# Reworked the output destination of the DVE row-maximum reduction in the fused attention and FFN kernel (`reduce_bank`, the `mx_ps` banks and the scratch tile)

A Trainium2 kernel in raw Bass, reviewed for correctness before it was run.

## The reference

~~~python
import numpy as np
import jax
import jax.numpy as jnp
def _softmax(x, axis=-1):
    return jax.nn.softmax(x, axis=axis)
def _gelu(x):
    return jax.nn.gelu(x, approximate=True)
def _silu(x):
    return jax.nn.silu(x)
def _sigmoid(x):
    return jax.nn.sigmoid(x)
def _layernorm(x, axis=-1, eps=1e-05):
    m = jnp.mean(x, axis=axis, keepdims=True)
    v = jnp.var(x, axis=axis, keepdims=True)
    return (x - m) / jnp.sqrt(v + eps)
def _scatter_add(tgt, idx, src, axis=0):
    return tgt.at[idx].add(src)
def _segment_sum(src, seg, n):
    return jax.ops.segment_sum(src, seg, n)
kernel_name = 'mk_seq_postln_d1_jaxref_r8_f6368e'
def setup_inputs(seed: int=0):
    np.random.seed(seed)
    _w = jnp.asarray
    def _L0_attn_setup():
        import jax, jax.numpy as jnp
        import numpy as np
        N_HEAD = 16
        N_EMBD = 128
        key = jax.random.key(seed)
        k1, k2 = jax.random.split(key)
        x = jax.random.normal(k1, (2, 256, N_EMBD), dtype=jnp.float32)
        w_qkv = jax.random.normal(k2, (N_EMBD, 3 * N_EMBD), dtype=jnp.float32) * N_EMBD ** (-0.5)
        return {'x': x, 'w_qkv': w_qkv}
    _L0_attn_in = _L0_attn_setup()
    def _L0_ffn_setup():
        import jax, jax.numpy as jnp
        import numpy as np
        DIM = 128
        HIDDEN = 384
        SCALE = 1.0 / 127.0
        def _dequant(w_int, dtype):
            return w_int.astype(dtype) * jnp.asarray(SCALE, dtype)
        key = jax.random.key(seed)
        k_x, k_g, k_u, k_d = jax.random.split(key, 4)
        x = jax.random.normal(k_x, (4, 256, DIM), dtype=jnp.float32)
        w_gate = jax.random.randint(k_g, (HIDDEN, DIM), -127, 128, dtype=jnp.int32)
        w_up = jax.random.randint(k_u, (HIDDEN, DIM), -127, 128, dtype=jnp.int32)
        w_down = jax.random.randint(k_d, (DIM, HIDDEN), -127, 128, dtype=jnp.int32)
        return {'x': x, 'w_gate': w_gate, 'w_up': w_up, 'w_down': w_down}
    _L0_ffn_in = _L0_ffn_setup()
    _d = {'L0_attn_x': _L0_attn_in['x'], 'L0_attn_w_qkv': _L0_attn_in['w_qkv'], 'L0_ffn_w_gate': _L0_ffn_in['w_gate'], 'L0_ffn_w_up': _L0_ffn_in['w_up'], 'L0_ffn_w_down': _L0_ffn_in['w_down']}
    _x0 = _d['L0_attn_x']
    _d['L0_attn_x'] = jax.random.normal(jax.random.fold_in(jax.random.key(seed), 1), (8, 512, 128), dtype=_x0.dtype)
    del _x0
    return _d
def reference(L0_attn_x, L0_attn_w_qkv, L0_ffn_w_gate, L0_ffn_w_up, L0_ffn_w_down):
    def _L0_attn_ref(x, w_qkv):
        import jax, jax.numpy as jnp
        import numpy as np
        N_HEAD = 16
        N_EMBD = 128
        B, T, C = x.shape
        H = N_HEAD
        D = C // H
        qkv = x @ w_qkv
        q, k, v = jnp.split(qkv, 3, axis=2)
        q = q.reshape(B, T, H, D).transpose(0, 2, 1, 3)
        k = k.reshape(B, T, H, D).transpose(0, 2, 1, 3)
        v = v.reshape(B, T, H, D).transpose(0, 2, 1, 3)
        att = jnp.einsum('bhtd,bhsd->bhts', q, k) / np.sqrt(D).astype(np.float32)
        causal = jnp.tril(jnp.ones((T, T), dtype=bool))
        att = jnp.where(causal, att, -jnp.inf)
        att = jax.nn.softmax(att, axis=-1)
        out = jnp.einsum('bhts,bhsd->bhtd', att, v)
        return out.transpose(0, 2, 1, 3).reshape(B, T, C)
    def _L0_ffn_ref(x, w_gate, w_up, w_down):
        import jax, jax.numpy as jnp
        import numpy as np
        DIM = 128
        HIDDEN = 384
        SCALE = 1.0 / 127.0
        def _dequant(w_int, dtype):
            return w_int.astype(dtype) * jnp.asarray(SCALE, dtype)
        wg = _dequant(w_gate, x.dtype)
        wu = _dequant(w_up, x.dtype)
        wd = _dequant(w_down, x.dtype)
        gate = jnp.einsum('bsd,hd->bsh', x, wg)
        up = jnp.einsum('bsd,hd->bsh', x, wu)
        h = jax.nn.silu(gate) * up
        return jnp.einsum('bsh,dh->bsd', h, wd)
    x = L0_attn_x
    x = _layernorm(x + _L0_attn_ref(x, L0_attn_w_qkv), axis=-1)
    x = _layernorm(x + _L0_ffn_ref(x, L0_ffn_w_gate, L0_ffn_w_up, L0_ffn_w_down), axis=-1)
    return x
_drawn_inputs = setup_inputs
def setup_inputs(seed=0):
    import zlib
    import numpy as np
    out = dict(_drawn_inputs(seed))
    spreads = {}
    factors = {}
    for name, (base, spread) in spreads.items():
        noise = np.random.default_rng([zlib.crc32(name.encode()), seed]).standard_normal(out[name].shape)
        drawn = base * np.exp(spread * noise) if base else spread * noise
        out[name] = jnp.asarray(drawn.astype(out[name].dtype))
    for name, factor in factors.items():
        out[name] = (out[name] * factor).astype(out[name].dtype)
    return out
~~~

## The kernel before

This version failed with a data race:

~~~text
RaceCondition: Single-core race (core 0)
WRITE(scrap) without proper synchronization with prior op WRITE(scrap) which is DVE instruction #9, but this WRITE is only synchronized with DVE instructions through #8.
Prior Instruction I-3300 : DVE TENSOR_TENSOR_REDUCE_ADD_MIN out=[dt.bfloat16@scrap_set:[[512, 128], [1, 512]], dt.float32@negmax0_set+7:[[16, 128], [1, 1]]] in=[dt.float32@psum_set+2048:[[4096, 128], [1, 512]], dt.float32@mask_set:[[512, 128], [1, 512]], 300000000000000000000000000000000000000, -1] isa_opcode=174 verify=True op_name=TENSOR_TENSOR_REDUCE_ADD_MIN rd1_en=True subdim=0 shape=CustomDveShape.TTSS imm2=0.0 row=1 perf_max=0 stateful=False 
Current Instruction I-3303 : DVE TENSOR_TENSOR_REDUCE_ADD_MIN out=[dt.bfloat16@scrap_set:[[512, 128], [1, 448]], dt.float32@negmax0_set+6:[[16, 128], [1, 1]]] in=[dt.float32@psum_set+2560:[[4096, 128], [1, 448]], dt.float32@mask_set+64:[[512, 128], [1, 448]], 300000000000000000000000000000000000000, -1] isa_opcode=174 verify=True op_name=TENSOR_TENSOR_REDUCE_ADD_MIN rd1_en=True subdim=0 shape=CustomDveShape.TTSS imm2=0.0 row=1 perf_max=0 stateful=False 
~~~

~~~python
from contextlib import ExitStack
import concourse.bass as bass
from concourse import mybir
F32 = mybir.dt.float32
BF16 = mybir.dt.bfloat16
I32 = mybir.dt.int32
ALU = mybir.AluOpType
ACT = mybir.ActivationFunctionType
AX = mybir.AxisListType
P = 128
B, T, C = 8, 512, 128
H, D = 16, 8
HID = 384
NB = T // P
HG = 4
NG = H // HG
SLOTS = 5
UNITS = 2 * SLOTS
QG = T // 64
MX_BANKS = 9
PARTS = 3
TERMS = PARTS * PARTS
KQ = TERMS * D
KS = KQ + PARTS
NM_DMAS = 16 * PARTS * 2
LAG = 2
VW = 32
MASKED = -3.0e38
SM_SCALE = 1.0 / float(D) ** 0.5
W_SCALE = 1.0 / 127.0
EPS = 1e-5
HC = HID // P
def key_block_place(h, j):
    return ((h, 0), (HG + h, 0), (2 * HG + h // 2, 256 * (h % 2)), (HG + h, 384))[j]
def max_segments(bank):
    pair, n = bank // 4, bank % 4
    if bank == 2 * 4:
        return [(0, 3, 0), (1, 3, 256)]
    return [(pair, 7 - n, 0)] + ([(pair, n - 1, 64 * (8 - n))] if n else [])
def attention_ffn(nc, x, w_qkv, w_gate, w_up, w_down, out):
    ctx = ExitStack()
    with ctx:
        def sb(name, shape, dt):
            return ctx.enter_context(nc.sbuf_tensor(name, shape, dt))
        def sem(name):
            return ctx.enter_context(nc.semaphore(name))
        psum = ctx.enter_context(nc.psum_tensor("psum", [P, 8, 512], F32))
        st_ps = [psum[:, 0:2, :], psum[:, 2:4, :]]
        mx_ps = [psum[:, 4, :], psum[:, 5, :]]
        pv_ps = psum[:, 6, :]
        misc = psum[:, 7, :]
        identf = sb("identf", [P, P], F32)
        identb = sb("identb", [P, P], BF16)
        mask = sb("mask", [P, T], F32)
        scrap = sb("scrap", [P, T], BF16)
        wqkv = sb("wqkv", [P, 3 * C], F32)
        wraw = sb("wraw", [P, 3, HID], I32)
        wdeq = sb("wdeq", [P, 3, HID], F32)
        wT = sb("wT", [P, 3, HID], F32)
        xa = sb("xa", [P, NB, C], F32)
        xT = sb("xT", [P, T], F32)
        res = sb("res", [P, B * NB, C], F32)
        r1 = sb("r1", [P, T], F32)
        parts = sb("parts", [P, 2, PARTS, T], BF16)
        qx = [sb(f"qx{u}", [P, H, T], BF16) for u in range(2)]
        kx = [sb(f"kx{u}", [P, H, T], BF16) for u in range(2)]
        vx = [sb(f"vx{u}", [P, NB, H, VW], F32) for u in range(2)]
        negmax = [sb(f"negmax{u}", [P, HG // 2 * QG], F32) for u in range(2)]
        nm_rest = [sb(f"nm_rest{u}", [P, HG * NB], F32) for u in range(2)]
        nm_parts = sb("nm_parts", [P, P // (HG * NB), HG * NB], BF16)
        nm_T = sb("nm_T", [PARTS * HG * NB, P], BF16)
        pt = [sb(f"pt{u}", [P, UNITS, 512], F32) for u in range(2)]
        oT = sb("oT", [P, T], F32)
        rsum = sb("rsum", [P, NB * HG], F32)
        attn = sb("attn", [P, NB, H, D], F32)
        scr_q = nc.dram_tensor("scr_q", (H * D, TERMS, T), BF16, kind="Internal").ap()
        scr_k = nc.dram_tensor("scr_k", (H * D, TERMS, T), BF16, kind="Internal").ap()
        stats = sb("stats", [P, 2, NB, 6], F32)
        mv = sb("mv", [P, 2, NB, 2], F32)
        veps = sb("veps", [P, 2, NB], F32)
        rstd = sb("rstd", [P, 2, NB], F32)
        minus_half = sb("minus_half", [P, NB], F32)
        x1 = [sb(f"x1_{u}", [P, NB, C], F32) for u in range(2)]
        x1T = [sb(f"x1T{u}", [P, T], F32) for u in range(2)]
        sg = [sb(f"sg{u}", [P, T], F32) for u in range(2)]
        hid = sb("hid", [P, HC, T], F32)
        r2 = sb("r2", [P, NB, C], F32)
        yo = [sb(f"yo{u}", [P, NB, C], F32) for u in range(2)]
        x_in = sem("x_in")
        res_in = sem("res_in")
        w_in = sem("w_in")
        wff_in = sem("wff_in")
        const_made = sem("const_made")
        zeroed = sem("zeroed")
        v_zeroed = sem("v_zeroed")
        pool_gate = sem("pool_gate")
        dve_gate = sem("dve_gate")
        ones_made = sem("ones_made")
        xt_made = sem("xt_made")
        q_made = sem("q_made")
        k_made = sem("k_made")
        v_made = sem("v_made")
        nm_turned = sem("nm_turned")
        o_turned = sem("o_turned")
        xt_copied = sem("xt_copied")
        hi_made = sem("hi_made")
        rest_made = sem("rest_made")
        mid_made = sem("mid_made")
        lo_made = sem("lo_made")
        scr_written = sem("scr_written")
        qk_loaded = [[sem(f"qk_loaded{u}{g}") for g in range(NG)] for u in range(2)]
        v_copied = sem("v_copied")
        mx_full = sem("mx_full")
        mx_reduced = sem("mx_reduced")
        nm_hi = sem("nm_hi")
        nm_rst = sem("nm_rst")
        nm_mid = sem("nm_mid")
        nm_split = sem("nm_split")
        nm_copied = sem("nm_copied")
        nm_loaded = sem("nm_loaded")
        st_full = sem("st_full")
        exp_done = sem("exp_done")
        diag_done = sem("diag_done")
        pv_done = sem("pv_done")
        attn_made = sem("attn_made")
        res_made = sem("res_made")
        out_stored = [sem(f"out_stored{u}") for u in range(2)]
        ot_copied = sem("ot_copied")
        rs_made = sem("rs_made")
        wff_deq = sem("wff_deq")
        wff_turned = sem("wff_turned")
        wff_copied = sem("wff_copied")
        st1_made = sem("st1_made")
        mv1_made = sem("mv1_made")
        ve1_made = sem("ve1_made")
        rstd1_made = sem("rstd1_made")
        x1_made = sem("x1_made")
        x1_turned = sem("x1_turned")
        x1t_copied = sem("x1t_copied")
        gate_full = sem("gate_full")
        up_full = sem("up_full")
        silu_done = sem("silu_done")
        hid_made = sem("hid_made")
        y_full = sem("y_full")
        r2_made = sem("r2_made")
        st2_made = sem("st2_made")
        mv2_made = sem("mv2_made")
        ve2_made = sem("ve2_made")
        rstd2_made = sem("rstd2_made")
        yo_made = sem("yo_made")
        x_v = x.rearrange("b (n p) c -> b p n c", p=P)
        out_v = out.rearrange("b (n p) c -> b p n c", p=P)
        def bodies(eng, body):
            with eng.Fori(0, (B - 2) // 2) as i:
                for u in range(2):
                    body(i, u, True, True)
            body((B - 2) // 2, 0, False, True)
            body((B - 2) // 2, 1, False, False)
        def fills(i, u, n):
            return i + (u + n // NG) // 2 + 1, (u + n // NG) % 2
        def whole_batches(eng, step):
            step(0, 0, True, False)
            with eng.Fori(0, (B - 4) // 2) as i:
                step(2 * i + 1, 1, False, False)
                step(2 * i + 2, 0, False, False)
            step(B - 3, 1, False, False)
            step(B - 2, 0, False, False)
            step(B - 1, 1, False, True)
        block = ctx.enter_context(nc.Block())
        @block.sync
        def _(sp):
            def load_x(b):
                sp.dma_start(xa[:], x_v[bass.ds(b, 1)].rearrange("a p n c -> (a p) n c")).then_inc(x_in, 16)
            def write_parts(b):
                sp.wait_ge(lo_made, 2 * b + 1)
                for t in range(PARTS):
                    sp.dma_start(scr_q[:, t::PARTS, :], parts[:, 0]).then_inc(scr_written, 16)
                sp.wait_ge(lo_made, 2 * b + 2)
                for t in range(PARTS):
                    sp.dma_start(scr_k[:, PARTS * t:PARTS * t + PARTS, :], parts[:, 1]).then_inc(scr_written, 16)
            def read_rows(b, u):
                sp.wait_ge(scr_written, 16 * 2 * PARTS * b + 16 * 2 * PARTS)
                for g in range(NG):
                    for dst, scr in ((qx[u], scr_q), (kx[u], scr_k)):
                        src = scr[g * HG * D:(g + 1) * HG * D].rearrange("(h d) e t -> (d e) h t", h=HG)
                        sp.dma_start(dst[0:KQ, g * HG:(g + 1) * HG, :], src).then_inc(qk_loaded[u][g], 16)
            def load_negmax(m, u, g):
                sp.wait_ge(nm_copied, m + 1)
                for t in range(PARTS):
                    for f in range(2):
                        h = g * HG + 2 * f
                        sp.dma_start(qx[u][KQ + t:KQ + t + 1, h:h + 2, :].rearrange("p e (i q) -> p (e i) q", q=64),
                                     nm_T[t * 2 * QG:(t + 1) * 2 * QG, 64 * f:64 * f + 64]).then_inc(nm_loaded, 16)
            for u in range(2):
                sp.sem_inc(out_stored[u], 16)
            load_x(0)
            sp.dma_start(wqkv[:], w_qkv).then_inc(w_in, 16)
            sp.wait_ge(xt_made, 1)
            load_x(1)
            for n, w in enumerate((w_gate, w_up)):
                sp.dma_start(wraw[:, n, :].rearrange("p (c d) -> p c d", c=HC),
                             w.rearrange("(c p) d -> p c d", p=P)).then_inc(wff_in, 16)
            sp.dma_start(wraw[:, 2, :], w_down).then_inc(wff_in, 16)
            sp.wait_ge(ones_made, 2)
            write_parts(0)
            read_rows(0, 0)
            for g in range(NG):
                sp.wait_ge(qk_loaded[0][g], 32)
            write_parts(1)
            read_rows(1, 1)
            sp.dma_start(res[:], x.rearrange("b (n p) c -> p (b n) c", p=P)).then_inc(res_in, 16)
            load_negmax(0, 0, 0)
            load_negmax(1, 0, 1)
            def body(i, u, prep, more):
                b = 2 * i + u
                if prep:
                    sp.wait_ge(xt_made, b + 2)
                    load_x(b + 2)
                for n in range(NG):
                    if more or n + 2 < NG:
                        load_negmax(NG * b + n + 2, fills(i, u, n + 2)[1], (n + 2) % NG)
                    if n == 2 and prep:
                        for g in range(NG):
                            sp.wait_ge(qk_loaded[1 - u][g], 32 * fills(i, u, NG)[0])
                        write_parts(b + 2)
                if prep:
                    sp.wait_ge(st_full, SLOTS * NG * b + SLOTS * NG)
                    read_rows(b + 2, u)
            bodies(sp, body)
            with sp.Fori(0, B // 2) as i:
                for u in range(2):
                    sp.wait_ge(yo_made, NB * 2 * i + NB * (u + 1))
                    sp.dma_start(out_v[bass.ds(2 * i + u, 1)].rearrange("a p n c -> (a p) n c"),
                                 yo[u][:]).then_inc(out_stored[u], 16)
            for u in range(2):
                sp.wait_ge(out_stored[u], 16 + 16 * (B // 2))
        @block.tensor
        def _(pe):
            free = [None]
            def take_misc(then):
                if free[0] is not None:
                    pe.wait_ge(*free[0])
                free[0] = then
            def transposes4(dst, src):
                for n in range(NB):
                    last = pe.transpose(dst[:, P * n:P * n + P], src[:, P * n:P * n + P], identf[:])
                return last
            def turn_x(b):
                pe.wait_ge(x_in, 16 * b + 16)
                take_misc((xt_copied, b + 1))
                transposes4(misc, xa[:].rearrange("p n c -> p (n c)")).then_inc(xt_made, 1)
            def project_qk(b, n):
                pe.wait_ge(xt_copied, b + 1)
                take_misc((rest_made, 2 * b + n + 1))
                pe.matmul(misc, wqkv[:, C * n:C * n + C], xT[:], start=True, stop=True).then_inc((q_made, k_made)[n], 1)
            def project_v(b):
                pe.wait_ge(xt_copied, b + 1)
                take_misc((v_copied, b + 1))
                for n in range(NB):
                    last = pe.matmul(misc[:, C * n:C * n + C], xT[:, P * n:P * n + P], wqkv[:, 2 * C:3 * C],
                                     start=True, stop=True)
                last.then_inc(v_made, 1)
            def turn_negmax(m):
                pe.wait_ge(nm_split, m + 1)
                take_misc((nm_copied, m + 1))
                pe.transpose(misc[:, 0:P // 2].bitcast(BF16),
                             nm_parts[:].rearrange("p t c -> p (t c)"), identb[:]).then_inc(nm_turned, 1)
            def turn_out(G):
                pe.wait_ge(ot_copied, G + 1)
                take_misc((attn_made, G + 2))
                transposes4(misc, oT[:]).then_inc(o_turned, 1)
            def score_slot(G, u, g, s):
                if s == 0:
                    pe.wait_ge(nm_loaded, NM_DMAS * G + NM_DMAS)
                if not (isinstance(G, int) and G == 0 and s < 2):
                    pe.wait_ge(exp_done, SLOTS * G + s - 1)
                for bank in (2 * s, 2 * s + 1):
                    blocks = [(h, j) for h in range(HG) for j in range(NB) if key_block_place(h, j)[0] == bank]
                    for n, (h, j) in enumerate(blocks):
                        col, width = key_block_place(h, j)[1], T - P * j
                        last = pe.matmul(st_ps[(g * SLOTS + s) % 2][:, bank % 2, col:col + width],
                                         kx[u][0:KS, HG * g + h, P * j:P * j + P],
                                         qx[u][0:KS, HG * g + h, P * j:T], start=(n == 0),
                                         stop=(n == len(blocks) - 1), skip_group_check=True)
                last.then_inc(st_full, 1)
            def max_bank(M, u, g, filled, bank):
                if bank == 0:
                    pe.wait_ge(qk_loaded[u][g], 32 * filled)
                if not (isinstance(M, int) and MX_BANKS * M + bank < 2):
                    pe.wait_ge(mx_reduced, MX_BANKS * M + bank - 1)
                segments = max_segments(bank)
                for n, (pair, i, col) in enumerate(segments):
                    for f in range(2):
                        h, width = HG * g + pair + 2 * f, 64 * (i + 1)
                        last = pe.matmul(mx_ps[(MX_BANKS * g + bank) % 2][64 * f:64 * f + 64, col:col + width],
                                         qx[u][0:KQ, h, 64 * i:64 * i + 64], kx[u][0:KQ, h, 0:width],
                                         start=(n == 0), stop=(n == len(segments) - 1), skip_group_check=True)
                last.then_inc(mx_full, 1)
            def values(G, b, u, g, j):
                if j == 0:
                    pe.wait_ge(v_copied, b + 1)
                    if not (isinstance(G, int) and G == 0):
                        pe.wait_ge(ot_copied, G)
                pe.wait_ge(diag_done, NB * G + (1, 2, 4, 3)[j])
                if j == 0:
                    pe.wait_ge(exp_done, SLOTS * G + SLOTS)
                for h in range(HG):
                    bank, col = key_block_place(h, j)
                    last = pe.matmul(pv_ps[VW * h:VW * h + VW, P * j:T], vx[u][:, j, HG * g + h, :],
                                     pt[g % 2][:, bank, col:col + T - P * j], start=(j == 0), stop=(j == NB - 1),
                                     skip_group_check=True)
                if j == NB - 1:
                    last.then_inc(pv_done, 1)
            pe.sem_inc(pv_done, 1)
            pe.wait_ge(const_made, 4)
            turn_x(0)
            pe.wait_ge(w_in, 16)
            project_qk(0, 0)
            project_qk(0, 1)
            project_v(0)
            turn_x(1)
            project_qk(1, 0)
            project_qk(1, 1)
            pe.wait_ge(wff_deq, 3)
            for n in range(3):
                take_misc((wff_copied, n + 1))
                for c in range(HC):
                    last = pe.transpose(misc[:, P * c:P * c + P], wdeq[:, n, P * c:P * c + P], identf[:])
                last.then_inc(wff_turned, 1)
            for M in range(LAG):
                for bank in range(MX_BANKS):
                    max_bank(M, 0, M, 1, bank)
                if M == 0:
                    turn_negmax(0)
            for s in range(SLOTS):
                score_slot(0, 0, 0, s)
                for bank in range(2 * s, min(2 * s + 2, MX_BANKS)):
                    max_bank(LAG, 0, LAG, 1, bank)
                if s == 1:
                    turn_negmax(1)
            free[0] = None
            def body(i, u, prep, more):
                b = 2 * i + u
                for n in range(NG if more else NG - 1):
                    G = NG * b + n + 1
                    for s in range(SLOTS):
                        score_slot(G, fills(i, u, n + 1)[1], (n + 1) % NG, s)
                        if more or n + 1 + LAG < NG:
                            filled, um = fills(i, u, n + 1 + LAG)
                            for bank in range(2 * s, min(2 * s + 2, MX_BANKS)):
                                max_bank(G + LAG, um, (n + 1 + LAG) % NG, filled, bank)
                        if s < NB:
                            values(G - 1, b, u, n, s)
                        if s == 0 and n == 2 and prep:
                            project_qk(b + 2, 0)
                        if s == 1 and (more or n + 2 < NG):
                            if n == 0:
                                pe.wait_ge(nm_copied, G + 1)
                                pe.wait_ge(attn_made, NG * b + 1)
                            turn_negmax(G + 1)
                        if s == 2:
                            if n == 0 and more:
                                project_v(b + 1)
                            if n == 1 and prep:
                                turn_x(b + 2)
                            if n == 2 and prep:
                                project_qk(b + 2, 1)
                        if s == SLOTS - 1:
                            turn_out(G - 1)
                free[0] = None
            bodies(pe, body)
            for j in range(NB):
                values(NG * B - 1, B - 1, 1, NG - 1, j)
            pe.wait_ge(attn_made, NG * B)
            turn_out(NG * B - 1)
            def turn_x1(c, u):
                pe.wait_ge(x1_made, NB * c + NB)
                if not (isinstance(c, int) and c == 0):
                    pe.wait_ge(x1t_copied, c)
                transposes4(psum[:, 0, :], x1[u][:].rearrange("p n c -> p (n c)")).then_inc(x1_turned, 1)
            def ffn(c, u, first, last_one):
                pe.wait_ge(x1t_copied, c + 1)
                for m in range(HC):
                    k = HC * u + m
                    if not (first and m < 2):
                        pe.wait_ge(silu_done, HC * c + m - 1)
                        pe.wait_ge(hid_made, HC * c + m - 1)
                    pe.matmul(psum[:, 1 + k % 2, :], wT[:, 0, P * m:P * m + P], x1T[u][:],
                              start=True, stop=True).then_inc(gate_full, 1)
                    pe.matmul(psum[:, 3 + k % 2, :], wT[:, 1, P * m:P * m + P], x1T[u][:],
                              start=True, stop=True).then_inc(up_full, 1)
                if not last_one:
                    turn_x1(c + 1, 1 - u)
                if not first:
                    pe.wait_ge(r2_made, c)
                for m in range(HC):
                    pe.wait_ge(hid_made, HC * c + m + 1)
                    for n in range(NB):
                        last = pe.matmul(psum[:, 5, C * n:C * n + C], hid[:, m, P * n:P * n + P],
                                         wT[:, 2, P * m:P * m + P], start=(m == 0 and n == 0),
                                         stop=(m == HC - 1 and n == NB - 1), skip_group_check=True)
                last.then_inc(y_full, 1)
            pe.wait_ge(wff_copied, 3)
            turn_x1(0, 0)
            whole_batches(pe, ffn)
        @block.scalar
        def _(act):
            copy = ACT.Copy
            def copy_xt(b):
                act.wait_ge(xt_made, b + 1)
                if not (isinstance(b, int) and b == 0):
                    act.wait_ge(k_made, b)
                    act.wait_ge(v_made, b)
                act.activation(xT[:], misc, copy).then_inc(xt_copied, 1)
            def first_part(b, n):
                act.wait_ge((q_made, k_made)[n], b + 1)
                if not (isinstance(b, int) and b == 0):
                    act.wait_ge(scr_written, 16 * 2 * PARTS * b)
                act.activation(parts[:, n, 0, :], misc, copy).then_inc(hi_made, 1)
            def copy_v(b, u):
                act.wait_ge(v_made, b + 1)
                if not (isinstance(b, int) and b < 2):
                    act.wait_ge(pv_done, NG * b - NG + 1)
                act.activation(vx[u][:, :, :, 0:D], misc.rearrange("p (n h d) -> p n h d", n=NB, h=H),
                               copy).then_inc(v_copied, 1)
            def exp_slot(G, g, s):
                act.wait_ge(st_full, SLOTS * G + s + 1)
                if s == 0 and not (isinstance(G, int) and G < 2):
                    act.wait_ge(pv_done, G)
                act.activation(pt[g % 2][:, 2 * s:2 * s + 2, :], st_ps[(g * SLOTS + s) % 2], ACT.Exp,
                               scale=SM_SCALE).then_inc(exp_done, 1)
            def copy_negmax(m):
                act.wait_ge(nm_turned, m + 1)
                if not (isinstance(m, int) and m == 0):
                    act.wait_ge(nm_loaded, NM_DMAS * m)
                act.activation(nm_T[:], misc[0:PARTS * HG * NB, 0:P // 2].bitcast(BF16), copy).then_inc(nm_copied, 1)
            def copy_out(G):
                act.wait_ge(pv_done, G + 2)
                if not (isinstance(G, int) and G == 0):
                    act.wait_ge(o_turned, G)
                act.activation(oT[:], pv_ps, copy).then_inc(ot_copied, 1)
            copy_xt(0)
            first_part(0, 0)
            first_part(0, 1)
            act.wait_ge(ones_made, 4)
            copy_v(0, 0)
            copy_xt(1)
            first_part(1, 0)
            first_part(1, 1)
            for n in range(3):
                act.wait_ge(wff_turned, n + 1)
                act.activation(wT[:, n, :], misc[:, 0:HID], copy).then_inc(wff_copied, 1)
            copy_negmax(0)
            for s in range(SLOTS):
                exp_slot(0, 0, s)
                if s == 1:
                    copy_negmax(1)
            def body(i, u, prep, more):
                b = 2 * i + u
                for n in range(NG if more else NG - 1):
                    G = NG * b + n + 1
                    for s in range(SLOTS):
                        exp_slot(G, (n + 1) % NG, s)
                        if s == 0 and n == 2 and prep:
                            first_part(b + 2, 0)
                        if s == 1 and (more or n + 2 < NG):
                            copy_negmax(G + 1)
                        if s == 2:
                            if n == 0 and more:
                                copy_v(b + 1, 1 - u)
                            if n == 1 and prep:
                                copy_xt(b + 2)
                            if n == 2 and prep:
                                first_part(b + 2, 1)
                        if s == 3:
                            copy_out(G - 1)
            bodies(act, body)
            copy_out(NG * B - 1)
            def copy_x1t(c, u):
                act.wait_ge(x1_turned, c + 1)
                if not (isinstance(c, int) and c < 2):
                    act.wait_ge(up_full, HC * c - HC)
                act.activation(x1T[u][:], psum[:, 0, :], copy).then_inc(x1t_copied, 1)
            def ffn(c, u, first, last_one):
                for m in range(HC):
                    k = HC * u + m
                    act.wait_ge(gate_full, HC * c + m + 1)
                    if not (first and m < 2):
                        act.wait_ge(hid_made, HC * c + m - 1)
                    act.activation(sg[k % 2][:], psum[:, 1 + k % 2, :], ACT.Silu).then_inc(silu_done, 1)
                if not last_one:
                    copy_x1t(c + 1, 1 - u)
            copy_x1t(0, 0)
            whole_batches(act, ffn)
        @block.vector
        def _(dve):
            def rest(b, n):
                dve.wait_ge(hi_made, 2 * b + n + 1)
                if not (isinstance(b, int) and b == 0 and n == 0):
                    dve.wait_ge(lo_made, 2 * b + n)
                dve.tensor_tensor(r1[:], misc, parts[:, n, 0, :], ALU.subtract).then_inc(rest_made, 1)
            def reduce_bank(M, g, bank):
                if bank == 0 and not (isinstance(M, int) and M < 2):
                    dve.wait_ge(nm_split, M - 1)
                dve.wait_ge(mx_full, MX_BANKS * M + bank + 1)
                dve.sem_inc(dve_gate, 1)
                for pair, i, col in max_segments(bank):
                    width = 64 * (i + 1)
                    last = dve.tensor_tensor_reduce(scrap[:, 0:width], mx_ps[(MX_BANKS * g + bank) % 2][:, col:col + width],
                                                    mask[:, T - width:T], -1.0, -MASKED, ALU.add, ALU.min,
                                                    negmax[g % 2][:, QG * pair + i:QG * pair + i + 1])
                last.then_inc(mx_reduced, 1)
            def normalise(G, g):
                dve.wait_ge(o_turned, G + 1)
                turned = misc.rearrange("p (r w) -> p r w", w=VW)
                dve.reciprocal(rsum[:], turned[:, :, D]).then_inc(rs_made, 1)
                if g == 0 and not (isinstance(G, int) and G == 0):
                    dve.wait_ge(res_made, res_count(G) + 1)
                dve.wait_ge(rs_made, G + 1)
                dve.tensor_tensor(attn[:, :, HG * g:HG * g + HG, :],
                                  misc.rearrange("p (n h w) -> p n h w", n=NB, h=HG)[:, :, :, 0:D],
                                  rsum[:].rearrange("p (n h) -> p n h", n=NB).unsqueeze(3)
                                  .to_broadcast([P, NB, HG, D]), ALU.mult).then_inc(attn_made, 1)
            batch = [0]
            def res_count(G):
                return batch[0]
            dve.sem_inc(attn_made, 1)
            for t in kx:
                dve.memset(t[64:96, :, :], 1.0).then_inc(ones_made, 1)
            for u in range(2):
                dve.wait_ge(v_zeroed, 2)
                dve.memset(vx[u][:, :, :, D:D + 1], 1.0).then_inc(ones_made, 1)
            for b in range(2):
                for n in range(2):
                    rest(b, n)
            dve.wait_ge(const_made, 4)
            for M in range(LAG):
                for bank in range(MX_BANKS):
                    reduce_bank(M, M, bank)
            for bank in range(MX_BANKS):
                reduce_bank(LAG, LAG, bank)
            def body(i, u, prep, more):
                b = 2 * i + u
                batch[0] = b
                for n in range(NG if more else NG - 1):
                    G = NG * b + n + 1
                    for s in range(SLOTS):
                        if more or n + 1 + LAG < NG:
                            for bank in range(2 * s, min(2 * s + 2, MX_BANKS)):
                                reduce_bank(G + LAG, (n + 1 + LAG) % NG, bank)
                        if n == 2 and prep and s in (0, 2):
                            rest(b + 2, s // 2)
                    normalise(G - 1, n)
            bodies(dve, body)
            def norm_stats(src, k, st_made, mv_made, count):
                for n in range(NB):
                    dve.bn_stats(stats[:, k, n, :], src(n)).then_inc(st_made, 1)
                dve.wait_ge(st_made, count)
                dve.sem_inc(dve_gate, 1)
                for n in range(NB):
                    dve.bn_aggr(mv[:, k, n, :], stats[:, k, n, :]).then_inc(mv_made, 1)
            def stats1(c):
                dve.wait_ge(res_made, c + 2)
                if not (isinstance(c, int) and c == 0):
                    dve.wait_ge(ve1_made, c)
                    dve.wait_ge(x1_made, NB * c)
                norm_stats(lambda n: res[:, bass.ds(NB * c + n, 1), :].rearrange("p a c -> p (a c)"), 0, st1_made,
                           mv1_made, NB * c + NB)
            def norm1(c, u):
                dve.wait_ge(rstd1_made, c + 1)
                if not (isinstance(c, int) and c < 2):
                    dve.wait_ge(x1_turned, c - 1)
                    dve.wait_ge(r2_made, c - 1)
                for n in range(NB):
                    dve.tensor_scalar(x1[u][:, n, :], res[:, bass.ds(NB * c + n, 1), :].rearrange("p a c -> p (a c)"),
                                      mv[:, 0, n, 0:1], rstd[:, 0, n:n + 1], ALU.subtract, ALU.mult).then_inc(x1_made, 1)
            def ffn(c, u, first, last_one):
                for m in range(HC):
                    k = HC * u + m
                    dve.wait_ge(silu_done, HC * c + m + 1)
                    dve.wait_ge(up_full, HC * c + m + 1)
                    if not first and m == 0:
                        dve.wait_ge(y_full, c)
                    dve.tensor_tensor(hid[:, m, :], psum[:, 3 + k % 2, :], sg[k % 2][:], ALU.mult).then_inc(hid_made, 1)
                    if m == 0 and not last_one:
                        norm1(c + 1, 1 - u)
                if not (last_one or isinstance(c, int) and c == B - 2):
                    stats1(c + 2)
                dve.wait_ge(y_full, c + 1)
                if not first:
                    dve.wait_ge(yo_made, NB * c)
                dve.tensor_tensor(r2[:].rearrange("p n c -> p (n c)"), psum[:, 5, :],
                                  x1[u][:].rearrange("p n c -> p (n c)"), ALU.add).then_inc(r2_made, 1)
                dve.wait_ge(r2_made, c + 1)
                norm_stats(lambda n: r2[:, n, :], 1, st2_made, mv2_made, NB * c + NB)
            stats1(0)
            norm1(0, 0)
            stats1(1)
            normalise(NG * B - 1, NG - 1)
            whole_batches(dve, ffn)
        @block.gpsimd
        def _(pool):
            pool.sem_inc(res_made, 1)
            pool.memset(identf[:], 0.0).then_inc(zeroed, 1)
            pool.memset(mask[:], 0.0).then_inc(zeroed, 1)
            pool.wait_ge(zeroed, 2)
            pool.affine_select(out=identf[:], in_=identf[:], pattern=[[-1, P]], compare_op=ALU.not_equal, fill=1.0,
                               base=0, channel_multiplier=1).then_inc(const_made, 1)
            for f in range(2):
                tri = mask[64 * f:64 * f + 64, T - 64:T]
                pool.wait_ge(const_made, 1 + f)
                pool.affine_select(out=tri, in_=tri, pattern=[[-1, 64]], compare_op=ALU.is_ge, fill=MASKED,
                                   base=0, channel_multiplier=1).then_inc(const_made, 1)
            pool.wait_ge(const_made, 3)
            pool.tensor_scalar(identb[:], identf[:], 1.0, 0.0, ALU.mult, ALU.add).then_inc(const_made, 1)
            for t in vx:
                pool.memset(t[:], 0.0).then_inc(v_zeroed, 1)
            pool.memset(minus_half[:], -0.5).then_inc(v_zeroed, 1)
            pool.memset(nm_parts[:], 0.0).then_inc(v_zeroed, 1)
            pool.wait_ge(v_zeroed, 4)
            def split_qk(b, n):
                pool.wait_ge(rest_made, 2 * b + n + 1)
                pool.sem_inc(pool_gate, 1)
                pool.tensor_scalar(parts[:, n, 1, :], r1[:], 1.0, 0.0, ALU.mult, ALU.add).then_inc(mid_made, 1)
                pool.wait_ge(mid_made, 2 * b + n + 1)
                pool.tensor_tensor(parts[:, n, 2, :], r1[:], parts[:, n, 1, :], ALU.subtract).then_inc(lo_made, 1)
            def split_negmax(M, g):
                nm = negmax[g % 2][:]
                pool.wait_ge(mx_reduced, MX_BANKS * M + MX_BANKS)
                if not (isinstance(M, int) and M == 0):
                    pool.wait_ge(nm_turned, M)
                pool.sem_inc(pool_gate, 1)
                pool.tensor_scalar(nm_parts[:, 0, :], nm, 1.0, 0.0, ALU.mult, ALU.add).then_inc(nm_hi, 1)
                pool.wait_ge(nm_hi, M + 1)
                pool.tensor_tensor(nm_rest[g % 2][:], nm, nm_parts[:, 0, :], ALU.subtract).then_inc(nm_rst, 1)
                pool.wait_ge(nm_rst, M + 1)
                pool.sem_inc(pool_gate, 1)
                pool.tensor_scalar(nm_parts[:, 1, :], nm_rest[g % 2][:], 1.0, 0.0, ALU.mult, ALU.add).then_inc(nm_mid, 1)
                pool.wait_ge(nm_mid, M + 1)
                pool.tensor_tensor(nm_parts[:, 2, :], nm_rest[g % 2][:], nm_parts[:, 1, :],
                                   ALU.subtract).then_inc(nm_split, 1)
            def clear_diagonal(G, g, s):
                for j in {1: (0,), 3: (1, 3), 4: (2,)}[s]:
                    bank, col = key_block_place(0, j)
                    step = 256 if j == 2 else 512
                    blocks = (pt[g % 2][:].rearrange("p b q -> p (b q)")[:, 512 * bank:512 * bank + HG * step]
                              .rearrange("p (h q) -> p h q", h=HG)[:, :, col:col + P])
                    pool.wait_ge(exp_done, SLOTS * G + s + 1)
                    pool.sem_inc(pool_gate, 1)
                    pool.affine_select(out=blocks, in_=blocks, pattern=[[0, HG], [1, P]], compare_op=ALU.is_ge,
                                       fill=0.0, base=0, channel_multiplier=-1).then_inc(diag_done, 1)
            def add_attention(b):
                if isinstance(b, int) and b == 0:
                    pool.wait_ge(res_in, 16)
                pool.wait_ge(attn_made, NG * b + NG + 1)
                x_b = res[:, bass.ds(NB * b, NB), :]
                pool.tensor_tensor(x_b, x_b, attn[:].rearrange("p n h d -> p n (h d)"), ALU.add).then_inc(res_made, 1)
            for b in range(2):
                for n in range(2):
                    split_qk(b, n)
            pool.wait_ge(wff_in, 48)
            for n in range(3):
                pool.tensor_scalar(wdeq[:, n, :], wraw[:, n, :], W_SCALE, 0.0, ALU.mult, ALU.add).then_inc(wff_deq, 1)
            split_negmax(0, 0)
            split_negmax(1, 1)
            pool.wait_ge(res_in, 16)
            clear_diagonal(0, 0, 1)
            clear_diagonal(0, 0, 3)
            clear_diagonal(0, 0, 4)
            split_negmax(2, 0)
            def body(i, u, prep, more):
                b = 2 * i + u
                for n in range(NG if more else NG - 1):
                    G = NG * b + n + 1
                    if n == 2 and prep:
                        split_qk(b + 2, 0)
                    clear_diagonal(G, (n + 1) % NG, 1)
                    clear_diagonal(G, (n + 1) % NG, 3)
                    if n == 2 and prep:
                        split_qk(b + 2, 1)
                    clear_diagonal(G, (n + 1) % NG, 4)
                    if more or n + 1 + LAG < NG:
                        split_negmax(G + LAG, (n + 1 + LAG) % NG)
                if more:
                    add_attention(b)
            bodies(pool, body)
            def inverse_deviation(c, k, mv_made, ve_made, rstd_made):
                pool.wait_ge(mv_made, NB * c + NB)
                pool.sem_inc(pool_gate, 1)
                pool.tensor_scalar(veps[:, k, :], mv[:, k, :, 1], 1.0, EPS, ALU.mult, ALU.add).then_inc(ve_made, 1)
                pool.wait_ge(ve_made, c + 1)
                pool.tensor_tensor(rstd[:, k, :], veps[:, k, :], minus_half[:], ALU.pow).then_inc(rstd_made, 1)
            def norm2(c, u):
                pool.wait_ge(rstd2_made, c + 1)
                if not (isinstance(c, int) and c < 2):
                    pool.wait_ge(out_stored[u], 8 * (c - u) + 16)
                pool.sem_inc(pool_gate, 1)
                for n in range(NB):
                    pool.tensor_scalar(yo[u][:, n, :], r2[:, n, :], mv[:, 1, n, 0:1], rstd[:, 1, n:n + 1],
                                       ALU.subtract, ALU.mult).then_inc(yo_made, 1)
            def ffn(c, u, first, last_one):
                if not (last_one or isinstance(c, int) and c == B - 2):
                    inverse_deviation(c + 2, 0, mv1_made, ve1_made, rstd1_made)
                inverse_deviation(c, 1, mv2_made, ve2_made, rstd2_made)
                norm2(c, u)
            inverse_deviation(0, 0, mv1_made, ve1_made, rstd1_made)
            inverse_deviation(1, 0, mv1_made, ve1_made, rstd1_made)
            add_attention(B - 1)
            whole_batches(pool, ffn)
_INS = ["L0_attn_x", "L0_attn_w_qkv", "L0_ffn_w_gate", "L0_ffn_w_up", "L0_ffn_w_down"]
def kernel(**inputs):
    import numpy as np
    import concourse.bacc as bacc
    from concourse.bass_utils import run_bass_kernel_spmd
    nc = bacc.Bacc("TRN2", target_bir_lowering=False, num_devices=1)
    arrays, args = {}, []
    for name in _INS:
        a = np.ascontiguousarray(inputs[name])
        arrays[name] = a
        args.append(nc.dram_tensor(name, a.shape, mybir.dt.from_np(a.dtype), kind="ExternalInput").ap())
    out = nc.dram_tensor("out", (B, T, C), F32, kind="ExternalOutput").ap()
    attention_ffn(nc, *args, out)
    return run_bass_kernel_spmd(nc, [arrays], core_ids=[0]).results[0]["out"]
~~~

## The change

The row-maximum pass needs only the accumulator column of `tensor_tensor_reduce`; its elementwise result is discarded. That result used to go to one shared SBUF tile, which every reduction rewrote with nothing ordering the writes. The change drops the tile and writes each result back over the PSUM segment it was computed from. The existing `mx_full` / `mx_reduced` handshake, which already guards those two banks, then also orders the discarded writes.

~~~diff
--- before.py
+++ after.py
@@ -51,9 +51,8 @@
         misc = psum[:, 7, :]
         identf = sb("identf", [P, P], F32)
         identb = sb("identb", [P, P], BF16)
         mask = sb("mask", [P, T], F32)
-        scrap = sb("scrap", [P, T], BF16)
         wqkv = sb("wqkv", [P, 3 * C], F32)
         wraw = sb("wraw", [P, 3, HID], I32)
         wdeq = sb("wdeq", [P, 3, HID], F32)
         wT = sb("wT", [P, 3, HID], F32)
@@ -505,10 +504,10 @@
                 dve.wait_ge(mx_full, MX_BANKS * M + bank + 1)
                 dve.sem_inc(dve_gate, 1)
                 for pair, i, col in max_segments(bank):
                     width = 64 * (i + 1)
-                    last = dve.tensor_tensor_reduce(scrap[:, 0:width], mx_ps[(MX_BANKS * g + bank) % 2][:, col:col + width],
-                                                    mask[:, T - width:T], -1.0, -MASKED, ALU.add, ALU.min,
+                    seg = mx_ps[(MX_BANKS * g + bank) % 2][:, col:col + width]
+                    last = dve.tensor_tensor_reduce(seg, seg, mask[:, T - width:T], -1.0, -MASKED, ALU.add, ALU.min,
                                                     negmax[g % 2][:, QG * pair + i:QG * pair + i + 1])
                 last.then_inc(mx_reduced, 1)
             def normalise(G, g):
                 dve.wait_ge(o_turned, G + 1)
~~~

## The check

The check is the build for the chip, then a run in the instruction-level simulator with its race detector on. The run must end, and the outputs must be finite and agree with the reference within bounds. The ways it can end:

A. it passes
B. a data race: two accesses to the same memory (SBUF, PSUM or DRAM) that nothing orders, a PSUM bank conflict among them
C. a semaphore race: a wait that different increments can meet, or an increment or clear that is not ordered with a wait and can change what the wait sees
D. deadlock or hang: instructions wait on each other for ever, whether the build finds the cycle, the simulator stops, or the run times out
E. NaN or inf turns up in an output or on the way
F. wrong values: finite, but they differ from the reference by more than the check allows
G. a read of memory that was never written or still holds another tile's data, or an access out of bounds
H. the build refuses the kernel: no space, an operand or instruction that the hardware rules do not allow, or a check of the builder such as low-precision accumulation
I. the chip stops the program with an error

## The review, before the run

**The reported race.** The log shows that the detector wants a semaphore even between two DVE writes to the same bytes. The flagged pair was bank 0's reduction and bank 1's first one, both on `scrap`. `scrap` is now gone and each reduction writes its elementwise result over `seg`, so every new write must be ordered against its neighbours.

**Same bank, two segments.** Both segments are reduced with no wait between them.
- `max_segments` gives columns 0:448 and 448:512, 0:384 and 384:512, 0:320 and 320:512, and for bank 8 0:256 and 256:512.
- All are disjoint, so neither reads nor writes meet.
- This is the place that deserves the least trust. The pair shares a 2 KiB bank, so a detector that tracked one engine's PSUM accesses by whole bank would flag it. Outside TensorE, a bank collision needs two engines, and both accesses here are DVE.

**Same bank, two trips later.** Let k = 9M + bank.
- PE waits `mx_reduced >= MX_BANKS * M + bank - 1`, which is k−1, so banks 0..k−2 are reduced.
- PE then writes and raises `mx_full`. DVE waits for k+1 before it touches the bank.
- The DVE write at k−2, the PE write at k and the DVE access at k therefore form one chain.
- Only the last segment increments, but DVE runs in order, and the detector's "through #8" counts that way.
- Parity holds across batches: `MX_BANKS * g + bank` differs from k by 36 per batch, which is even.

**Banks 4 and 5 in the FFN.** PE reuses them for `psum[:, 3 + k % 2, :]` and `psum[:, 5, :]`. `turn_x1(0, 0)` waits `x1_made`, which DVE raises after its last reduction. This is safe.

**Stale 3e38 in PSUM.** Masked elements leave about 3.0e38 in the bank, finite in fp32.
- The next fill's first matmul on each half has `start=True`, which clears the written bits for those quadrants.
- The second segment has `start=False` and lands on columns whose bits are clear, so it overwrites. DVE writes do not set the bits (the Trainium skill, "PSUM — Partial Sum Buffer").
- Every fill covers all 512 columns, and nothing else reads `mx_ps`; scores are recomputed into `st_ps`.

**Operand rules.** The output is now fp32, legal for a VectorE write to PSUM. Only one tensor input is in PSUM; `mask` is in SBUF. The operation is in place over identical addresses, and the log shows `perf_max=0`, so no split-port order arises. The accumulator still goes to SBUF.

**`negmax`.** Each reduction writes its own column. Reuse two groups later waits `nm_split >= M - 1`, which follows the Pool split that read it.

**Code past the earlier stop.** The old run ended at the second DVE reduction, so later code needs its own check.
- `nm_parts` is rewritten after `nm_turned >= M`. `nm_T` is rewritten after `nm_loaded >= 96 * m`, and six DMAs give 96.
- `misc` has one user at a time through `take_misc`. At the batch edge, explicit waits on `nm_copied` and `attn_made` replace the forgotten entry.
- `pt` is rewritten after `pv_done >= G`, given the initial increment. The diagonal counts 1, 2, 4, 3 match Pool's order j = 0, 1, 3, 2.
- `qx` / `kx` rows are refilled after `st_full >= 20b + 20`. Scratch is rewritten after `qk_loaded`.
- `rsum`, `attn`, `stats`, `mv`, `rstd`, `hid` and `r2` each have a wait, direct or transitive, between reuses.

**Deadlock.** At n = 2, DVE reduces banks 0–1, then runs `rest(b + 2, 0)`, which needs PE's `project_qk` at s = 0. PE issues that after max banks 0–1 and needs only bank 1 of the previous pair by then. The s = 2 step works the same way. `split_negmax(G + LAG)` precedes `turn_negmax` by one iteration. No cycle was found.

**Numerics.** −(score + mask) reduced by min from 3e38 gives the negated maximum, exactly as before; the output dtype does not alter the accumulator.

Chances: A 74%, B 12%, C 1%, D 2%, E 2%, F 3%, G 1%, H 4%, I 1%.

Forecast: A.

## The result

The version passed the check.

## Why

The two versions differ only in where `tensor_tensor_reduce` puts its elementwise result, which is now fp32 instead of bf16, and in the removed tile. The earlier run stopped on two writes of `scrap`. The printed operands are bank 0 (`psum_set+2048`, 512 wide) and bank 1 (`psum_set+2560`, 448 wide). With waits and bare semaphore increments left out of the count, four memsets and four `rest` calls are DVE instructions 1 to 8, so instruction 9 is the first reduction, and the log says the next one was synchronised only "through #8". The changed version passed, so the new destination removes that race and adds none the detector reports.

**Banks two fills apart.** With k = 9M + bank, PE waits `pe.wait_ge(mx_reduced, MX_BANKS * M + bank - 1)`, that is k − 1. Fills 0 to k − 2 are then reduced, and k − 2 is the last user of that bank. PE fills it and increments `mx_full`. DVE waits `dve.wait_ge(mx_full, MX_BANKS * M + bank + 1)` before it reads or writes. The handshake already protected DVE's read of the bank, and the discarded write now travels inside the same interval. With `- 2` in place of `- 1` in the PE wait, the fill could run beside that access (not run).

**Parity.** The bank is chosen by `(MX_BANKS * g + bank) % 2`, while the counts use M. They differ by 9 × 4 = 36 per batch, which is even. An odd product would break the match between bank and count at a batch edge (not run).

**Two segments of one bank.** No wait separates them, so they must not meet. For n = 1, 2, 3 the columns are 0:448 and 448:512, 0:384 and 384:512, 0:320 and 320:512. Bank 8 has 0:256 and 256:512. In-place output inherits this separation. Two scratch tiles chosen by bank parity, still written at `[:, 0:width]`, would make the two segments meet from column 0 with nothing between them (not run).

**The next fill.** The bank now holds discarded results, masked ones near 3e38 in size. Both halves issue `start=(n == 0)`, so f = 0 clears the written bits of partitions 0–63 and f = 1 those of 64–127. The later segment has `start=False` and finds clear bits, so it overwrites. DVE writes do not set the bits (the Trainium skill, "PSUM — Partial Sum Buffer"). Each fill covers all 512 columns. A start flag only for f = 0 would let the other half add to old contents (not run).

**Operand form and values.** The output is fp32, only one tensor input is in PSUM, and input and output share one access pattern. The maximum comes from the accumulator column in `negmax`, and the elementwise result has no other reader. The next split and the scores in `st_ps` never see it.

**Later use of the banks.** The FFN reuses banks 4 and 5. PE first waits `pe.wait_ge(x1_made, NB * c + NB)`, and DVE raises `x1_made` after its last reduction in code order.

The pass covers the rest of the kernel too, but no run leaves out any of its other waits. It does not show which of them are needed. It shows that the detector accepts two DVE accesses to disjoint columns of one PSUM bank with no wait between them; it does not show how it would treat two engines there, since DVE is the only engine in that pair. It gives no error figures, so the numerical margin is unknown.

## On a chip

The pass does not show how silicon handles this DVE instruction reading and writing the same PSUM addresses, nor the real timing of the five engines; nothing shown measures either. Collisions in the two `mx_ps` banks during the maximum pass look excluded by the code: from the third fill on, PE waits until `mx_reduced` reports DVE finished with the bank, and DVE waits for `mx_full` before it touches it.

## The review in hindsight

The forecast was right. The deciding step was the chain "The DVE write at k−2, the PE write at k and the DVE access at k therefore form one chain", worked with the real wait counts, together with the list of disjoint columns inside each bank. The step on clear written bits closed the new danger that the change brought, stale large values under the next fill.

One weak spot is the deadlock paragraph. "PE issues that after max banks 0–1 and needs only bank 1 of the previous pair by then" does not follow the waits: before `project_qk` at s = 0, PE's fills of banks 0 and 1 need banks 7 and 8 of the previous group reduced. DVE reduces those in the preceding iteration, ahead of the `rest` that needs the projection, so the conclusion stands although the count given does not support it. The doubt about whole-bank tracking was not closed for DVE by the printed text, although PE's `transposes4` had already written disjoint columns of one bank with no wait between them before the earlier run stopped; the run closed it for DVE as far as this check goes.

## What to carry to other kernels

A result nobody reads is still a write, and the race detector may demand an order between two such writes even on one engine. Before sending discarded output over its own input, check that nothing needs the input afterwards, that an existing handshake covers that buffer for both read and write, and that pieces handled between two waits are disjoint. If the buffer is a PSUM bank, also check that the output has a 4-byte dtype and that the next matmul group clears the written bits on every quadrant and covers every column that will be read.
